# A change to a kernel

A Trainium2 kernel in raw Bass. Each change is traced through the code before it is run; then its result is given, and at the end why.

## The inputs

From the reference program:

~~~python
kernel_name = 'mk_gnn_preln_d1_gnn_r8_c4ee98'
_drawn_inputs = setup_inputs
def setup_inputs(seed: int=0):
    np.random.seed(seed)
    _w = jnp.asarray
    def _rec_inputs():
        import jax
        import jax.numpy as jnp
        _gk = jax.random.key(seed)
        x = -0.000202 + 1 * jax.random.normal(jax.random.fold_in(_gk, 1), (6250, 128), jnp.float32)
        src = jax.random.randint(jax.random.fold_in(_gk, 2), (200000,), 0, 6250, jnp.int32)
        dst = jnp.minimum((6250 * jax.random.uniform(jax.random.fold_in(_gk, 3), (200000,)) ** 2.0).astype(jnp.int32), 49999)
        _o = jnp.argsort(dst, stable=True)
        src = src[_o]
        dst = dst[_o]
        edge_attr_4 = -0.000107899 + 1.00008 * jax.random.normal(jax.random.fold_in(_gk, 11), (200000, 4), jnp.float32)
        edge_attr_8 = jax.random.uniform(jax.random.fold_in(_gk, 12), (200000, 8), jnp.float32, 0.0, 1)
        return (x, src, dst, edge_attr_4, edge_attr_8)
    x, src, dst, edge_attr_4, edge_attr_8 = _rec_inputs()
    def _L0_gnn_setup():
        import jax, jax.numpy as jnp
        import numpy as np
        MUL = 32
        N_NODES = 6250
        N_EDGES = 100000
        R3 = np.sqrt(3.0).astype(np.float32)
        key = jax.random.key(seed)
        ks = jax.random.split(key, 12)
        inp = {}
        inp['node_feats'] = jax.random.normal(ks[0], (N_NODES, 4 * MUL), dtype=jnp.float32)
        inp['edge_attrs'] = jax.random.normal(ks[1], (N_EDGES, 4), dtype=jnp.float32)
        inp['edge_feats'] = jax.random.uniform(ks[2], (N_EDGES, 8), dtype=jnp.float32)
        inp['edge_index'] = jax.random.randint(ks[3], (2, N_EDGES), 0, N_NODES)
        inp['W_up_s'] = jax.random.normal(ks[4], (MUL, MUL), dtype=jnp.float32)
        inp['W_up_v'] = jax.random.normal(ks[5], (MUL, MUL), dtype=jnp.float32)
        inp['A1'] = jax.random.normal(ks[6], (8, 64), dtype=jnp.float32) / np.sqrt(8.0)
        inp['b1'] = jnp.zeros((64,), dtype=jnp.float32)
        inp['A2'] = jax.random.normal(ks[7], (64, 64), dtype=jnp.float32) / np.sqrt(64.0)
        inp['b2'] = jnp.zeros((64,), dtype=jnp.float32)
        inp['A3'] = jax.random.normal(ks[8], (64, 4 * MUL), dtype=jnp.float32) * (10.0 * np.sqrt(6.0 / (64 + 4 * MUL)))
        inp['W_out_s'] = jax.random.normal(ks[9], (2 * MUL, MUL), dtype=jnp.float32)
        inp['W_out_v'] = jax.random.normal(ks[10], (2 * MUL, MUL), dtype=jnp.float32)
        return inp
    _L0_gnn_all = _L0_gnn_setup()
    _L0_gnn_in = {k: v for k, v in _L0_gnn_all.items() if k in ('W_up_s', 'W_up_v', 'A1', 'b1', 'A2', 'b2', 'A3', 'W_out_s', 'W_out_v')}
    del _L0_gnn_all
    return {'x': x, 'src': src, 'dst': dst, 'edge_attr_4': edge_attr_4, 'edge_attr_8': edge_attr_8, 'L0_gnn_W_up_s': _L0_gnn_in['W_up_s'], 'L0_gnn_W_up_v': _L0_gnn_in['W_up_v'], 'L0_gnn_A1': _L0_gnn_in['A1'], 'L0_gnn_b1': _L0_gnn_in['b1'], 'L0_gnn_A2': _L0_gnn_in['A2'], 'L0_gnn_b2': _L0_gnn_in['b2'], 'L0_gnn_A3': _L0_gnn_in['A3'], 'L0_gnn_W_out_s': _L0_gnn_in['W_out_s'], 'L0_gnn_W_out_v': _L0_gnn_in['W_out_v']}
def setup_inputs(seed=0):
    import zlib
    import numpy as np
    out = dict(_drawn_inputs(seed))
    spreads = {'L0_gnn_b1': (0.0, 0.1), 'L0_gnn_b2': (0.0, 0.1)}
    factors = {}
    for name, (base, spread) in spreads.items():
        noise = np.random.default_rng([zlib.crc32(name.encode()), seed]).standard_normal(out[name].shape)
        drawn = base * np.exp(spread * noise) if base else spread * noise
        out[name] = jnp.asarray(drawn.astype(out[name].dtype))
    for name, factor in factors.items():
        out[name] = (out[name] * factor).astype(out[name].dtype)
    return out
~~~

## The kernel

This version passes the check below. Parts that the changes do not touch are left out, as marked.

~~~python
from contextlib import ExitStack
import numpy as np
import concourse.bass as bass
from concourse import mybir
F32, I32 = mybir.dt.float32, mybir.dt.int32
ALU, ACT, AX = mybir.AluOpType, mybir.ActivationFunctionType, mybir.AxisListType
P = 128
MUL = 32
F = 4 * MUL
HID = 64
EF = 8
N_NODES, N_EDGES = 6250, 200000
NT = -(-N_NODES // P)
NPAD = NT * P
CT = 7
NCH = NT // CT
PIECES = [(0, 4), (4, 3)]
GROUP = 2 * P
QT = 4
QUADS = 4
OW = QT
TILES = QT * QUADS
BLOCK = TILES * P
BODY = 2
QB = BODY * QUADS
NJ = -(-N_EDGES // (BLOCK * BODY))
NB = NJ * BODY
NW = NB * BLOCK // GROUP
HT = TILES // 2
EPAD = NB * BLOCK
W = 32
GP = 112
XW = NPAD + W
MAX_ROUNDS = NPAD // W + 1
PICK_SLOT = QT * QB - 1
PICK_STEPS = 6
PICK_BLOCKS = [NT * c // PICK_STEPS for c in range(PICK_STEPS + 1)]
SLOTS = 2
MSG_SLOTS = 4
HOT_SLOTS = 4
OCTS = QB // 2
CH = 2 * F
WINDOW_LAG = 2 * OW
EPS = 1e-5
MLP_HALF = HT * P // 2
MLP_WEIGHT_LOADS = 2 * 5
OUT_WEIGHT_LOADS = 2 + 3 * 2
OCT_EDGES = 2 * QT * P
LAST_EDGES = N_EDGES - (NJ - 1) * BODY * BLOCK
MSG_CREDIT = QB
SCATTER_CREDIT = MSG_SLOTS
W_CREDIT = QB
SUMS_CREDIT = 2
TURN_CREDIT = 2
OUT_CREDIT = 2
ADD_CREDIT = 2 * OW
SRC_CREDIT = 16
PICKED_CREDIT = 1
HALF_CREDIT = 2
def quad_tiles(p):
    o, half = divmod(p, 2)
    begins = [o * OCT_EDGES + w * GROUP + half * P for w in range(OW)]
    return sum(b < LAST_EDGES for b in begins)
def quad_gathers(p):
    return QT - 1 if QT * (p + 1) - 1 == PICK_SLOT else QT
def gnn_layer_kernel(nc, x, xT, src, dst, dst_groups, picks, attr, efT, Wus, Wuv, A1, b1, A2, b2, A3, Wos, Wov, outT):
    table = nc.dram_tensor("node_table", (NPAD, F), F32, kind="Internal").ap()
    starts_dram = nc.dram_tensor("window_starts", (1, NW), F32, kind="Internal").ap()
    spans_dram = nc.dram_tensor("window_spans", (1, NW), F32, kind="Internal").ap()
    ctx = ExitStack()
    with ctx:
        def sb(name, shape, dt=F32):
            return ctx.enter_context(nc.sbuf_tensor(name, shape, dt))
        def pb(name, shape):
            return ctx.enter_context(nc.psum_tensor(name, shape, F32))
        def sem(name):
            return ctx.enter_context(nc.semaphore(name))
# ... lines 78 to 82 left out
        a3_bd = sb("a3_bd", [2 * HID, 2 * F])
        b1_sb = sb("b1_sb", [2 * HID, 1])
        b2_sb = sb("b2_sb", [2 * HID, 1])
# ... lines 86 to 106 left out
        scaled_eps = sb("scaled_eps", [P, 1])
        std = sb("std", [P, NT])
        rstd = sb("rstd", [P, NT])
        rows = sb("rows", [P, QT * QB, F])
        msgs = sb("msgs", [P, MSG_SLOTS, QT, 2, F])
        onehot = sb("onehot", [P, HOT_SLOTS, HT, 4, W])
        rel = sb("rel", [P, HT])
        sums = sb("sums", [P, 2, CH + F])
        sums_t = sb("sums_t", [P, 2, 2, P])
        h1 = sb("h1", [2 * HID, 2, MLP_HALF])
        h2 = sb("h2", [2 * HID, BODY, 2, MLP_HALF])
        ef_in = sb("ef_in", [2 * EF, BODY, 2 * MLP_HALF])
        attr_in = sb("attr_in", [P, BODY, TILES * 4])
        dst_in = sb("dst_in", [P, BODY, TILES], I32)
        picks_in = sb("picks_in", [P, P], I32)
        node_i = sb("node_i", [P, NT], I32)
        src_in = sb("src_in", [P, BODY, TILES], I32)
        x_sb = sb("x_sb", [P, NT, F])
# ... lines 125 to 129 left out
        ps2 = pb("ps2", [P, 1, 512])
# ... lines 131 to 159 left out
        table_stored = sem("table_stored")
# ... lines 161 to 166 left out
        round_step = sem("round_step")
        ef_loaded = [sem(f"ef_loaded{b}") for b in range(BODY)]
        attr_loaded = [sem(f"attr_loaded{b}") for b in range(BODY)]
        src_loaded = [sem(f"src_loaded{b}") for b in range(BODY)]
        gathered = [sem(f"gathered{p}") for p in range(QB)]
        src_again = sem("src_again")
        picks_loaded = sem("picks_loaded")
        pick_ready = sem("pick_ready")
        pick_used = sem("pick_used")
        picked = sem("picked")
        slots_claimed = sem("slots_claimed")
        l1_done = sem("l1_done")
        h1_ready = sem("h1_ready")
        l2_done = sem("l2_done")
        h2_ready = sem("h2_ready")
        w_ready = sem("w_ready")
        msgs_ready = sem("msgs_ready")
        rel_ready = sem("rel_ready")
        eq_ready = sem("eq_ready")
        onehot_ready = sem("onehot_ready")
        scatter_done = sem("scatter_done")
        sums_copied = sem("sums_copied")
        sums_turned = sem("sums_turned")
        turned_copied = sem("turned_copied")
        out_ready = sem("out_ready")
        window_added = sem("window_added")
        out_stored = sem("out_stored")
        round_sems = [round_step, *ef_loaded, *attr_loaded, *src_loaded, *gathered, src_again, picks_loaded, pick_ready, pick_used, picked, slots_claimed, l1_done, h1_ready, l2_done,
                      h2_ready, w_ready, msgs_ready, rel_ready, eq_ready, onehot_ready, scatter_done, sums_copied, sums_turned, turned_copied, out_ready,
                      window_added]
        with nc.Block() as block:
# ... lines 198 to 412 left out
        with nc.Fori(0, rounds):
            with nc.Block() as block:
                @block.sync
                def _(sp):
                    def load_ef(j, b):
                        sp.dma_start(ef_in[:, b, :], efT[bass.ds(j * BODY + b, 1), :, :].rearrange("a p n -> (a p) n")
                                     ).then_inc(ef_loaded[b], 16)
                    def load_attr(j, b):
                        n = bass.ds(j * BODY + b, 1)
                        sp.dma_start(attr_in[:, b, :], attr[n, :, :].rearrange("a p n -> (a p) n")).then_inc(attr_loaded[b], 16)
                        sp.dma_start(dst_in[:, b, :], dst[n, :, :].rearrange("a p n -> (a p) n")).then_inc(attr_loaded[b], 16)
                    def load_src(j, b):
                        sp.dma_start(src_in[:, b, :], src[bass.ds(j * BODY + b, 1), :, :].rearrange("a p n -> (a p) n")
                                     ).then_inc(src_loaded[b], 16)
                    def load_picks(j):
                        sp.dma_start(picks_in[:, :], picks[bass.ds(j, 1), :].broadcast_to([P, P])).then_inc(picks_loaded, 16)
                    load_picks(0)
                    for b in range(BODY):
                        sp.sem_inc(src_loaded[b], SRC_CREDIT)
                    for b in range(BODY):
                        load_ef(0, b)
                        load_attr(0, b)
                    sp.wait_ge(pick_ready, PICK_STEPS)
                    load_picks(1)
                    with sp.Fori(0, NJ - 1) as j:
                        for b in range(BODY):
                            last_quad = b * QUADS + QUADS - 1
                            sp.wait_ge(gathered[last_quad], j * 16 * quad_gathers(last_quad) + 16 * quad_gathers(last_quad))
                            load_src(j + 1, b)
                            sp.wait_ge(l1_done, j * 2 * BODY + 2 * b + 2)
                            load_ef(j + 1, b)
                            sp.wait_ge(onehot_ready, j * 2 * BODY + 2 * b + 2)
                            load_attr(j + 1, b)
                        sp.wait_ge(pick_ready, j * PICK_STEPS + 2 * PICK_STEPS)
                        load_picks(j + 2)
                    for p in range(QB):
                        sp.wait_ge(gathered[p], (NJ - 1) * 16 * quad_gathers(p) + 16 * quad_tiles(p))
                    for b in range(BODY):
# ... lines 451 to 453 left out
                def _(pool):
                    pool.wait_ge(table_stored, 16 * NCH * len(PIECES))
                    def gather(j, p, tiles=QT):
# ... lines 457 to 461 left out
                        for t in range(tiles):
                            at = QT * k + t
                            pool.indirect_dma_start(
                                out=rows[:, QT * p + t, :], out_offset=None, in_=table,
                                in_offset=bass.IndirectOffsetOnAxis(ap=src_in[:, b, at:at + 1], axis=0),
                            ).then_inc(gathered[p], 16)
                    with pool.Fori(0, NJ - 1) as j:
                        for p in range(QB):
                            gather(j, p, quad_gathers(p))
                    for p in range(QB):
                        gather(NJ - 1, p, quad_tiles(p))
                    for p in range(QB):
                        pool.wait_ge(gathered[p], (NJ - 1) * 16 * quad_gathers(p) + 16 * quad_tiles(p))
                    pool.dma_reset()
                @block.scalar
                def _(act):
# ... lines 478 to 481 left out
                    def silu_1(j, o):
                        m = j * OCTS + o
                        act.wait_ge(l1_done, m + 1)
                        act.wait_ge(l2_done, m + 1)
                        act.activation(h1[:, o % 2, :], ps1[:, 0, :], ACT.Silu, bias=b1_sb[:, 0:1]).then_inc(h1_ready, 1)
                    def silu_2(j, o):
                        m = j * OCTS + o
                        b, h = divmod(o, 2)
                        act.wait_ge(l2_done, m + 1 + HALF_CREDIT)
                        act.wait_ge(w_ready, j * QB + 2 * o + 2)
                        act.activation(h2[:, b, h, :], ps2[:, 0, :], ACT.Silu, bias=b2_sb[:, 0:1]).then_inc(h2_ready, 1)
                    def copy_sums(j, o, picks=True):
                        act.wait_ge(scatter_done, j * QB + 2 * o + 2 + SCATTER_CREDIT)
                        act.wait_ge(sums_turned, j * OCTS + o + 1)
                        cols = CH + F if picks and o < PICK_STEPS // 2 else CH
                        if cols > CH:
                            act.wait_ge(picked, j * 2 + (1 if o == 2 else 0) + PICKED_CREDIT)
                        act.activation(sums[:, o % 2, 0:cols], pss[:, o % 2, 0:cols], ACT.Copy).then_inc(sums_copied, 1)
                    def copy_turned(j, o):
                        act.wait_ge(sums_turned, j * OCTS + o + 1 + TURN_CREDIT)
                        act.wait_ge(out_ready, j * OCTS + o + 1)
                        act.activation(sums_t[:, o % 2], pst.rearrange("p (k n) -> p k n", k=2),
                                       ACT.Copy).then_inc(turned_copied, 1)
                    def iteration(j, first=False, last=False):
                        for o in range(OCTS):
                            ahead = (j, o + 2) if o + 2 < OCTS else (j + 1, o + 2 - OCTS)
                            before = not (first and o == 0)
                            if before:
                                copy_sums(j, o - 1, not last)
                            if not (last and o + 2 >= OCTS):
                                silu_1(*ahead)
                            if before:
                                copy_turned(j, o - 1)
                            if not (last and o + 2 >= OCTS):
                                silu_2(*ahead)
                    for o in range(2):
                        silu_1(0, o)
# ... lines 519 to 521 left out
                    with act.Fori(1, NJ - 1) as j:
                        iteration(j)
                    iteration(NJ - 1, last=True)
                    copy_sums(NJ - 1, OCTS - 1, False)
                    copy_turned(NJ - 1, OCTS - 1)
                @block.vector
                def _(dve):
                    dve.sem_inc(msgs_ready, MSG_CREDIT)
# ... lines 530 to 544 left out
                            start_now[:, bass.ds(j * 2 * QB + g * OW, OW)].unsqueeze(1).broadcast_to([P, 2, OW]),
                            ALU.subtract).then_inc(rel_ready, 1)
                    def equal(j, g):
                        dve.wait_ge(rel_ready, j * 4 + g + 1)
                        dve.tensor_tensor(eq, iota_ps.unsqueeze(1).broadcast_to([P, HT, W]),
                                          rel[:, :].unsqueeze(2).broadcast_to([P, HT, W]),
                                          ALU.is_equal).then_inc(eq_ready, 1)
                    def scale(j, g):
                        b, h = divmod(g, 2)
                        dve.wait_ge(eq_ready, j * 4 + g + 1)
                        dve.tensor_tensor(
                            onehot[:, g, :, :, :],
                            eq.unsqueeze(2).broadcast_to([P, HT, 4, W]),
                            attr_in[:, b, h * 4 * HT:(h + 1) * 4 * HT].rearrange("p (t c) -> p t c", c=4)
                            .unsqueeze(3).broadcast_to([P, HT, 4, W]),
                            ALU.mult).then_inc(onehot_ready, 1)
                    def pick_blocks(j, c):
                        if c == 0:
                            dve.wait_ge(picks_loaded, j * 16 + 16)
                        n = slice(PICK_BLOCKS[c], PICK_BLOCKS[c + 1])
                        nt = PICK_BLOCKS[c + 1] - PICK_BLOCKS[c]
                        dve.tensor_tensor(pick[:, n, :], picks_in[:, :].unsqueeze(1).broadcast_to([P, nt, P]),
                                          node_ps[:, n].unsqueeze(2).broadcast_to([P, nt, P]),
                                          ALU.is_equal).then_inc(pick_ready, 1)
                    def place_picked(j, n):
                        dve.wait_ge(sums_copied, j * OCTS + 2 + n + SUMS_CREDIT)
                        dve.wait_ge(picked, j * 2 + n + PICKED_CREDIT)
                        so_far = rows[:, PICK_SLOT, :] if n else sums[:, 1, CH:CH + F]
                        dve.tensor_tensor(rows[:, PICK_SLOT, :], so_far, sums[:, 0, CH:CH + F],
                                          ALU.add).then_inc(picked, 1)
                        if n:
                            dve.wait_ge(picked, j * 2 + 2 + PICKED_CREDIT)
                    def messages(j, p, tiles):
                        dve.wait_ge(gathered[p], j * 16 * quad_gathers(p) + 16 * tiles)
                        dve.wait_ge(w_ready, j * QB + p + 1 + W_CREDIT)
                        dve.wait_ge(scatter_done, j * QB + p + 1)
                        g = rows[:, QT * p:QT * (p + 1), :].rearrange("p t (c u) -> p t c u", c=4)
                        m = msgs[:, p % MSG_SLOTS].rearrange("p t k (c u) -> p t k c u", c=4)
                        w = psw[:, p % SLOTS]
                        dve.tensor_tensor(m[:, :, :, 0, :], g[:, :, 0, :].unsqueeze(2).broadcast_to([P, QT, 2, MUL]),
# ... lines 585 to 589 left out
                    def add_window(j, n):
                        o, i = divmod(n, OW)
                        (start,) = nc.values_load_multi_w_load_instructions(
                            start_at[0:1, bass.ds(j * 2 * QB + n, 1)], engines=[mybir.EngineType.DVE],
                            min_val=0, max_val=NPAD,
                            skip_runtime_bounds_check_because="the round's first steps clamp the starts")[1]
                        if i == 0:
                            dve.wait_ge(out_ready, j * OCTS + o + 1 + OUT_CREDIT)
                        dve.wait_ge(window_added, j * 2 * QB + n + ADD_CREDIT)
                        at = xT_sb[:, bass.ds(start, W)]
                        dve.tensor_tensor(at, at, pso[:, i * W:(i + 1) * W], ALU.add).then_inc(window_added, 1)
                    def iteration(j, first=False, last=False):
                        for p in range(QB):
                            g = p // 2 + 1
                            ahead = (j + g // 4, g % 4) if not (last and 2 * g >= QB) else None
                            n = 2 * p - WINDOW_LAG
                            if p % 2 == 0 and not (first and n < 0):
                                for i in range(OW):
                                    add_window(j, n + i)
                            if not last and p in (QB - 3, QB - 1):
                                place_picked(j, (p - QB + 3) // 2)
                            messages(j, p, quad_tiles(p) if last else quad_gathers(p))
                            if not last and 1 <= p <= PICK_STEPS:
                                dve.wait_ge(pick_used, j * PICK_STEPS + p)
                                pick_blocks(j + 1, p - 1)
                            if ahead and p % 2 == 0:
                                relative(*ahead)
                                equal(*ahead)
                            elif ahead:
                                scale(*ahead)
# ... lines 620 to 625 left out
                    with dve.Fori(1, NJ - 1) as j:
                        iteration(j)
                    iteration(NJ - 1, last=True)
                    for n in range(2 * QB - WINDOW_LAG, 2 * QB):
                        add_window(NJ - 1, n)
                @block.tensor
                def _(pe):
# ... lines 633 to 648 left out
                    def layer_3(j, p):
                        o, half = divmod(p, 2)
                        b, h = divmod(o, 2)
                        pe.wait_ge(h2_ready, j * OCTS + o + 1 + HALF_CREDIT)
                        pe.wait_ge(msgs_ready, j * QB + p - 1 + MSG_CREDIT)
                        for i in range(2):
                            last = nc.tensor.matmul(
                                psw[:, p % SLOTS, 2 * i:2 * i + 2].rearrange("p b c d e -> p (b c d e)"),
                                h2[:, b, h, (2 * half + i) * P:(2 * half + i + 1) * P], a3_bd[:, :], start=True, stop=True)
                        last.then_inc(w_ready, 1)
                    def scatter(j, p):
                        o, half = divmod(p, 2)
# ... lines 661 to 664 left out
                        for c in range(4):
                            for w in range(OW):
# ... lines 667 to 670 left out
                                else:
                                    moving = m[:, 1, :].rearrange("p (k u) -> p k u", k=4)[:, 0:c + 1:c, :]
                                    to = acc.rearrange("p (k u) -> p k u", k=8)[:, 3 + c:8:4 - c, :]
                                last = nc.tensor.matmul(to, onehot[:, o, QT * half + w, c, :], moving,
                                                        start=(half == 0 and c == 0), stop=(half == 1 and c == 3),
                                                        skip_group_check=True)
                        last.then_inc(scatter_done, 1)
                    def pick_rows(j, p):
                        pe.wait_ge(pick_ready, j * PICK_STEPS + p + 1)
                        o = p // 2
                        for t in range(PICK_BLOCKS[p], PICK_BLOCKS[p + 1]):
                            last = nc.tensor.matmul(pss[:, o % 2, CH:CH + F], pick[:, t, :], tab_sb[:, t, :],
                                                    start=False, stop=(p % 2 == 1 and t == PICK_BLOCKS[p + 1] - 1),
                                                    skip_group_check=True)
                        last.then_inc(pick_used, 1)
                    def turn(j, o):
                        pe.wait_ge(sums_copied, j * OCTS + o + 1 + SUMS_CREDIT)
                        pe.wait_ge(window_added, j * 2 * QB + OW * o + ADD_CREDIT)
                        pe.wait_ge(turned_copied, j * OCTS + o + TURN_CREDIT)
                        for k in range(2):
                            last = nc.tensor.transpose(pst[:, k * P:(k + 1) * P], sums[:, o % 2, k * P:(k + 1) * P],
                                                       identity[:, :])
                        last.then_inc(sums_turned, 1)
                    def project(j, o):
                        pe.wait_ge(turned_copied, j * OCTS + o + 1 + TURN_CREDIT)
                        for k in range(2):
                            last = nc.tensor.matmul(pso, w_out[:, k, :], sums_t[:, o % 2, k, :],
                                                    start=(k == 0), stop=(k == 1))
                        last.then_inc(out_ready, 1)
                    def iteration(j, first=False, last=False):
                        for p in range(QB):
                            o, half = divmod(p, 2)
                            ahead = (j, o + 2) if o + 2 < OCTS else (j + 1, o + 2 - OCTS)
                            if p + 1 < QB:
                                layer_3(j, p + 1)
                            elif not last:
                                layer_3(j + 1, 0)
                            if half == 1 and not (first and o == 0):
                                project(j, o - 1)
                            if not (last and o + 2 >= OCTS):
                                (layer_1, layer_2)[half](*ahead)
                            if half == 0 and not (first and o == 0):
                                turn(j, o - 1)
                            if half == 0:
                                scatter(j, p)
                            if not last and p < PICK_STEPS:
                                pick_rows(j, p)
                            if half == 1:
                                scatter(j, p)
# ... lines 720 to 725 left out
                    with pe.Fori(1, NJ - 1) as j:
                        iteration(j)
                    iteration(NJ - 1, last=True)
                    turn(NJ - 1, OCTS - 1)
                    project(NJ - 1, OCTS - 1)
            first_sem, last_sem = round_sems[0].num, round_sems[-1].num
            assert last_sem - first_sem == len(round_sems) - 1
            nc.all_engine_barrier(sems_to_clear=range(first_sem, last_sem + 1))
        with nc.Block() as block:
            @block.sync
            def _(sp):
                sp.dma_start(outT, xT_sb[:, 0:NPAD]).then_inc(out_stored, 16)
                sp.wait_ge(out_stored, 16)
FEATURES = np.concatenate([np.arange(MUL)] + [MUL + 3 * np.arange(MUL) + i for i in range(3)])
WEIGHT_COLUMNS = np.concatenate([MUL * k + np.arange(MUL) for k in (0, 2, 1, 3)])
def kernel(x, src, dst, edge_attr_4, edge_attr_8, L0_gnn_W_up_s, L0_gnn_W_up_v, L0_gnn_A1, L0_gnn_b1, L0_gnn_A2,
# ... lines 742 to 744 left out
    x, src, dst = np.asarray(x), np.asarray(src), np.asarray(dst)
    attr, ef = np.asarray(edge_attr_4), np.asarray(edge_attr_8)
    pad = EPAD - N_EDGES
    x_pad = np.pad(x, ((0, NPAD - N_NODES), (0, 0)))
    dst_pad = np.pad(dst, (0, pad), mode="edge")
    octs = lambda a: a.reshape(NB, OCTS // BODY, OW, 2, P, -1).transpose(0, 1, 3, 2, 4, 5)
    tiles = lambda a: np.ascontiguousarray(octs(a).reshape(NB, TILES, P, -1).transpose(0, 2, 1, 3).reshape(NB, P, -1))
    senders = tiles(np.pad(src, (0, pad)))
    picks = senders.reshape(NJ, BODY, P, TILES)[:, PICK_SLOT // TILES, :, PICK_SLOT % TILES]
    arrays = {
        "x": x_pad,
        "xT": np.ascontiguousarray(x_pad[:, FEATURES].T),
        "src": senders,
        "picks": np.pad(picks, ((0, 1), (0, 0))),
        "dst": tiles(dst_pad),
        "dst_groups": dst_pad.reshape(GP, NW // GP, GROUP),
        "attr": tiles(np.pad(attr, ((0, pad), (0, 0)))),
        "efT": np.ascontiguousarray(octs(np.pad(ef, ((0, pad), (0, 0)))).reshape(NB, TILES // 2, 2, P, EF)
                                    .transpose(0, 2, 4, 1, 3).reshape(NB, 2 * EF, BLOCK // 2)),
        "Wus": np.asarray(L0_gnn_W_up_s),
        "Wuv": np.asarray(L0_gnn_W_up_v),
        "A1": np.asarray(L0_gnn_A1),
# ... lines 767 to 774 left out
    args = {n: nc.dram_tensor(f"in_{n}", a.shape, mybir.dt.from_np(a.dtype), kind="ExternalInput").ap()
            for n, a in arrays.items()}
    outT = nc.dram_tensor("out_T", (F, NPAD), F32, kind="ExternalOutput").ap()
# ... lines 778 to 784 left out
~~~

## The check

Each version is built for the chip and then run in the instruction-level simulator with its race detector on. The run must end, and the outputs must be finite and agree with the reference within bounds. A version can fail by a data race, a semaphore race, a deadlock, NaN or inf, wrong values, a read of memory that it has not written, or a refusal by the build. The simulator fills memory that was never written with NaN and refuses most reads of bytes that still belong to an earlier tile.

## Change 1, to the kernel above

~~~diff
--- before.py
+++ after.py
@@ -21,18 +21,26 @@
 OW = QT
 TILES = QT * QUADS
 BLOCK = TILES * P
-BODY = 2
+BODY = 4
 QB = BODY * QUADS
-NJ = -(-N_EDGES // (BLOCK * BODY))
-NB = NJ * BODY
+NB = -(-N_EDGES // (BLOCK * 2)) * 2
+NJ = -(-NB // BODY)
+NBP = NJ * BODY
+LAST_QUADS = (NB - (NJ - 1) * BODY) * QUADS
+LAST_OCTS = LAST_QUADS // 2
+RING = 2 * QUADS
+HBUF = 2
 NW = NB * BLOCK // GROUP
 HT = TILES // 2
-EPAD = NB * BLOCK
+EPAD = NBP * BLOCK
 W = 32
 GP = 112
 XW = NPAD + W
 MAX_ROUNDS = NPAD // W + 1
-PICK_SLOT = QT * QB - 1
+PICK_SLOT = QT * RING - 1
+SINGLE_SLOT = PICK_SLOT + 1
+SINGLE_PART = P // BODY
+PICKS = QB // RING
 PICK_STEPS = 6
 PICK_BLOCKS = [NT * c // PICK_STEPS for c in range(PICK_STEPS + 1)]
 SLOTS = 2
@@ -47,9 +55,9 @@
 OUT_WEIGHT_LOADS = 2 + 3 * 2
 OCT_EDGES = 2 * QT * P
 LAST_EDGES = N_EDGES - (NJ - 1) * BODY * BLOCK
-MSG_CREDIT = QB
+MSG_CREDIT = RING
 SCATTER_CREDIT = MSG_SLOTS
-W_CREDIT = QB
+W_CREDIT = RING
 SUMS_CREDIT = 2
 TURN_CREDIT = 2
 OUT_CREDIT = 2
@@ -62,8 +70,12 @@
     begins = [o * OCT_EDGES + w * GROUP + half * P for w in range(OW)]
     return sum(b < LAST_EDGES for b in begins)
 def quad_gathers(p):
-    return QT - 1 if QT * (p + 1) - 1 == PICK_SLOT else QT
-def gnn_layer_kernel(nc, x, xT, src, dst, dst_groups, picks, attr, efT, Wus, Wuv, A1, b1, A2, b2, A3, Wos, Wov, outT):
+    if p == QB - 1:
+        return QT - 2
+    return QT - 1 if p % RING == RING - 1 else QT
+def quad_slot(p):
+    return QT * (p % RING) + (1 if p == QB - 1 else 0)
+def gnn_layer_kernel(nc, x, xT, src, dst, dst_groups, picks, singles, attr, efT, Wus, Wuv, A1, b1, A2, b2, A3, Wos, Wov, outT):
     table = nc.dram_tensor("node_table", (NPAD, F), F32, kind="Internal").ap()
     starts_dram = nc.dram_tensor("window_starts", (1, NW), F32, kind="Internal").ap()
     spans_dram = nc.dram_tensor("window_spans", (1, NW), F32, kind="Internal").ap()
@@ -107,17 +119,18 @@
         scaled_eps = sb("scaled_eps", [P, 1])
         std = sb("std", [P, NT])
         rstd = sb("rstd", [P, NT])
-        rows = sb("rows", [P, QT * QB, F])
+        rows = sb("rows", [P, SINGLE_SLOT + 1, F])
         msgs = sb("msgs", [P, MSG_SLOTS, QT, 2, F])
         onehot = sb("onehot", [P, HOT_SLOTS, HT, 4, W])
         rel = sb("rel", [P, HT])
         sums = sb("sums", [P, 2, CH + F])
         sums_t = sb("sums_t", [P, 2, 2, P])
         h1 = sb("h1", [2 * HID, 2, MLP_HALF])
-        h2 = sb("h2", [2 * HID, BODY, 2, MLP_HALF])
+        h2 = sb("h2", [2 * HID, HBUF, 2, MLP_HALF])
         ef_in = sb("ef_in", [2 * EF, BODY, 2 * MLP_HALF])
         attr_in = sb("attr_in", [P, BODY, TILES * 4])
         dst_in = sb("dst_in", [P, BODY, TILES], I32)
+        list_in = sb("list_in", [1, P], I32)
         picks_in = sb("picks_in", [P, P], I32)
         node_i = sb("node_i", [P, NT], I32)
         src_in = sb("src_in", [P, BODY, TILES], I32)
@@ -170,6 +183,9 @@
         src_loaded = [sem(f"src_loaded{b}") for b in range(BODY)]
         gathered = [sem(f"gathered{p}") for p in range(QB)]
         src_again = sem("src_again")
+        list_loaded = sem("list_loaded")
+        singles_claimed = sem("singles_claimed")
+        singles_gathered = [sem(f"singles_gathered{b}") for b in range(BODY)]
         picks_loaded = sem("picks_loaded")
         pick_ready = sem("pick_ready")
         pick_used = sem("pick_used")
@@ -191,7 +207,7 @@
         out_ready = sem("out_ready")
         window_added = sem("window_added")
         out_stored = sem("out_stored")
-        round_sems = [round_step, *ef_loaded, *attr_loaded, *src_loaded, *gathered, src_again, picks_loaded, pick_ready, pick_used, picked, slots_claimed, l1_done, h1_ready, l2_done,
+        round_sems = [round_step, *ef_loaded, *attr_loaded, *src_loaded, *gathered, src_again, list_loaded, singles_claimed, *singles_gathered, picks_loaded, pick_ready, pick_used, picked, slots_claimed, l1_done, h1_ready, l2_done,
                       h2_ready, w_ready, msgs_ready, rel_ready, eq_ready, onehot_ready, scatter_done, sums_copied, sums_turned, turned_copied, out_ready,
                       window_added]
         with nc.Block() as block:
@@ -424,8 +440,35 @@
                     def load_src(j, b):
                         sp.dma_start(src_in[:, b, :], src[bass.ds(j * BODY + b, 1), :, :].rearrange("a p n -> (a p) n")
                                      ).then_inc(src_loaded[b], 16)
+                    def load_list(j):
+                        sp.dma_start(list_in[:, :], singles[bass.ds(j, 1), :]).then_inc(list_loaded, 16)
+                    def claim_singles(j):
+                        sp.wait_ge(list_loaded, j * 16 + 16)
+                        sp.sem_inc(singles_claimed, 1)
+                        sp.wait_ge(msgs_ready, j * QB + MSG_CREDIT)
+                        sp.sem_inc(singles_claimed, 1)
+                    def gather_singles(b):
+                        e0 = b * SINGLE_PART
+                        nodes = nc.values_load_multi_w_load_instructions(
+                            list_in[0:1, e0:e0 + SINGLE_PART], engines=[mybir.EngineType.SP], min_val=0, max_val=NPAD - 1,
+                            skip_runtime_bounds_check_because="the senders are node numbers")[1]
+                        for e, node in enumerate(nodes, e0):
+                            sp.dma_start(rows[e:e + 1, SINGLE_SLOT, :], table[bass.ds(node, 1), :]
+                                         ).then_inc(singles_gathered[b], 16)
+                    def load_block(j, b):
+                        last_quad = b * QUADS + QUADS - 1
+                        sp.wait_ge(gathered[last_quad], j * 16 * quad_gathers(last_quad) + 16 * quad_gathers(last_quad))
+                        load_src(j + 1, b)
+                        sp.wait_ge(l1_done, j * OCTS + 2 * b + 2)
+                        load_ef(j + 1, b)
+                        sp.wait_ge(onehot_ready, j * OCTS + 2 * b + 2)
+                        load_attr(j + 1, b)
+                    def next_picks(j, i):
+                        sp.wait_ge(pick_ready, (j * PICKS + i + 2) * PICK_STEPS)
+                        load_picks(j * PICKS + i + 2)
                     def load_picks(j):
                         sp.dma_start(picks_in[:, :], picks[bass.ds(j, 1), :].broadcast_to([P, P])).then_inc(picks_loaded, 16)
+                    load_list(0)
                     load_picks(0)
                     for b in range(BODY):
                         sp.sem_inc(src_loaded[b], SRC_CREDIT)
@@ -434,17 +477,19 @@
                         load_attr(0, b)
                     sp.wait_ge(pick_ready, PICK_STEPS)
                     load_picks(1)
+                    sp.wait_ge(table_stored, 16 * NCH * len(PIECES))
                     with sp.Fori(0, NJ - 1) as j:
+                        claim_singles(j)
                         for b in range(BODY):
-                            last_quad = b * QUADS + QUADS - 1
-                            sp.wait_ge(gathered[last_quad], j * 16 * quad_gathers(last_quad) + 16 * quad_gathers(last_quad))
-                            load_src(j + 1, b)
-                            sp.wait_ge(l1_done, j * 2 * BODY + 2 * b + 2)
-                            load_ef(j + 1, b)
-                            sp.wait_ge(onehot_ready, j * 2 * BODY + 2 * b + 2)
-                            load_attr(j + 1, b)
-                        sp.wait_ge(pick_ready, j * PICK_STEPS + 2 * PICK_STEPS)
-                        load_picks(j + 2)
+                            gather_singles(b)
+                            if b == BODY - 1:
+                                load_list(j + 1)
+                            if b > 0:
+                                load_block(j, b - 1)
+                            if b == RING // QUADS:
+                                next_picks(j, 0)
+                        load_block(j, BODY - 1)
+                        next_picks(j, 1)
                     for p in range(QB):
                         sp.wait_ge(gathered[p], (NJ - 1) * 16 * quad_gathers(p) + 16 * quad_tiles(p))
                     for b in range(BODY):
@@ -462,13 +507,13 @@
                         for t in range(tiles):
                             at = QT * k + t
                             pool.indirect_dma_start(
-                                out=rows[:, QT * p + t, :], out_offset=None, in_=table,
+                                out=rows[:, quad_slot(p) + t, :], out_offset=None, in_=table,
                                 in_offset=bass.IndirectOffsetOnAxis(ap=src_in[:, b, at:at + 1], axis=0),
                             ).then_inc(gathered[p], 16)
                     with pool.Fori(0, NJ - 1) as j:
                         for p in range(QB):
                             gather(j, p, quad_gathers(p))
-                    for p in range(QB):
+                    for p in range(LAST_QUADS):
                         gather(NJ - 1, p, quad_tiles(p))
                     for p in range(QB):
                         pool.wait_ge(gathered[p], (NJ - 1) * 16 * quad_gathers(p) + 16 * quad_tiles(p))
@@ -489,13 +534,14 @@
                         b, h = divmod(o, 2)
                         act.wait_ge(l2_done, m + 1 + HALF_CREDIT)
                         act.wait_ge(w_ready, j * QB + 2 * o + 2)
-                        act.activation(h2[:, b, h, :], ps2[:, 0, :], ACT.Silu, bias=b2_sb[:, 0:1]).then_inc(h2_ready, 1)
+                        act.activation(h2[:, b % HBUF, h, :], ps2[:, 0, :], ACT.Silu, bias=b2_sb[:, 0:1]).then_inc(h2_ready, 1)
                     def copy_sums(j, o, picks=True):
                         act.wait_ge(scatter_done, j * QB + 2 * o + 2 + SCATTER_CREDIT)
                         act.wait_ge(sums_turned, j * OCTS + o + 1)
-                        cols = CH + F if picks and o < PICK_STEPS // 2 else CH
+                        k = o % (RING // 2)
+                        cols = CH + F if picks and k < PICK_STEPS // 2 else CH
                         if cols > CH:
-                            act.wait_ge(picked, j * 2 + (1 if o == 2 else 0) + PICKED_CREDIT)
+                            act.wait_ge(picked, (j * PICKS + o // (RING // 2)) * 2 + (1 if k == 2 else 0) + PICKED_CREDIT)
                         act.activation(sums[:, o % 2, 0:cols], pss[:, o % 2, 0:cols], ACT.Copy).then_inc(sums_copied, 1)
                     def copy_turned(j, o):
                         act.wait_ge(sums_turned, j * OCTS + o + 1 + TURN_CREDIT)
@@ -503,16 +549,16 @@
                         act.activation(sums_t[:, o % 2], pst.rearrange("p (k n) -> p k n", k=2),
                                        ACT.Copy).then_inc(turned_copied, 1)
                     def iteration(j, first=False, last=False):
-                        for o in range(OCTS):
+                        for o in range(LAST_OCTS if last else OCTS):
                             ahead = (j, o + 2) if o + 2 < OCTS else (j + 1, o + 2 - OCTS)
                             before = not (first and o == 0)
                             if before:
                                 copy_sums(j, o - 1, not last)
-                            if not (last and o + 2 >= OCTS):
+                            if not (last and o + 2 >= LAST_OCTS):
                                 silu_1(*ahead)
                             if before:
                                 copy_turned(j, o - 1)
-                            if not (last and o + 2 >= OCTS):
+                            if not (last and o + 2 >= LAST_OCTS):
                                 silu_2(*ahead)
                     for o in range(2):
                         silu_1(0, o)
@@ -522,8 +568,8 @@
                     with act.Fori(1, NJ - 1) as j:
                         iteration(j)
                     iteration(NJ - 1, last=True)
-                    copy_sums(NJ - 1, OCTS - 1, False)
-                    copy_turned(NJ - 1, OCTS - 1)
+                    copy_sums(NJ - 1, LAST_OCTS - 1, False)
+                    copy_turned(NJ - 1, LAST_OCTS - 1)
                 @block.vector
                 def _(dve):
                     dve.sem_inc(msgs_ready, MSG_CREDIT)
@@ -545,15 +591,15 @@
                             start_now[:, bass.ds(j * 2 * QB + g * OW, OW)].unsqueeze(1).broadcast_to([P, 2, OW]),
                             ALU.subtract).then_inc(rel_ready, 1)
                     def equal(j, g):
-                        dve.wait_ge(rel_ready, j * 4 + g + 1)
+                        dve.wait_ge(rel_ready, j * OCTS + g + 1)
                         dve.tensor_tensor(eq, iota_ps.unsqueeze(1).broadcast_to([P, HT, W]),
                                           rel[:, :].unsqueeze(2).broadcast_to([P, HT, W]),
                                           ALU.is_equal).then_inc(eq_ready, 1)
                     def scale(j, g):
                         b, h = divmod(g, 2)
-                        dve.wait_ge(eq_ready, j * 4 + g + 1)
+                        dve.wait_ge(eq_ready, j * OCTS + g + 1)
                         dve.tensor_tensor(
-                            onehot[:, g, :, :, :],
+                            onehot[:, g % HOT_SLOTS, :, :, :],
                             eq.unsqueeze(2).broadcast_to([P, HT, 4, W]),
                             attr_in[:, b, h * 4 * HT:(h + 1) * 4 * HT].rearrange("p (t c) -> p t c", c=4)
                             .unsqueeze(3).broadcast_to([P, HT, 4, W]),
@@ -566,19 +612,22 @@
                         dve.tensor_tensor(pick[:, n, :], picks_in[:, :].unsqueeze(1).broadcast_to([P, nt, P]),
                                           node_ps[:, n].unsqueeze(2).broadcast_to([P, nt, P]),
                                           ALU.is_equal).then_inc(pick_ready, 1)
-                    def place_picked(j, n):
-                        dve.wait_ge(sums_copied, j * OCTS + 2 + n + SUMS_CREDIT)
-                        dve.wait_ge(picked, j * 2 + n + PICKED_CREDIT)
+                    def place_picked(j, i, n):
+                        dve.wait_ge(sums_copied, j * OCTS + i * RING // 2 + 2 + n + SUMS_CREDIT)
+                        dve.wait_ge(picked, (j * PICKS + i) * 2 + n + PICKED_CREDIT)
                         so_far = rows[:, PICK_SLOT, :] if n else sums[:, 1, CH:CH + F]
                         dve.tensor_tensor(rows[:, PICK_SLOT, :], so_far, sums[:, 0, CH:CH + F],
                                           ALU.add).then_inc(picked, 1)
                         if n:
-                            dve.wait_ge(picked, j * 2 + 2 + PICKED_CREDIT)
-                    def messages(j, p, tiles):
+                            dve.wait_ge(picked, (j * PICKS + i) * 2 + 2 + PICKED_CREDIT)
+                    def messages(j, p, tiles, singles):
                         dve.wait_ge(gathered[p], j * 16 * quad_gathers(p) + 16 * tiles)
+                        if singles:
+                            for b in range(BODY):
+                                dve.wait_ge(singles_gathered[b], j * 16 * SINGLE_PART + 16 * SINGLE_PART)
                         dve.wait_ge(w_ready, j * QB + p + 1 + W_CREDIT)
                         dve.wait_ge(scatter_done, j * QB + p + 1)
-                        g = rows[:, QT * p:QT * (p + 1), :].rearrange("p t (c u) -> p t c u", c=4)
+                        g = rows[:, quad_slot(p):quad_slot(p) + QT, :].rearrange("p t (c u) -> p t c u", c=4)
                         m = msgs[:, p % MSG_SLOTS].rearrange("p t k (c u) -> p t k c u", c=4)
                         w = psw[:, p % SLOTS]
                         dve.tensor_tensor(m[:, :, :, 0, :], g[:, :, 0, :].unsqueeze(2).broadcast_to([P, QT, 2, MUL]),
@@ -599,19 +648,20 @@
                         at = xT_sb[:, bass.ds(start, W)]
                         dve.tensor_tensor(at, at, pso[:, i * W:(i + 1) * W], ALU.add).then_inc(window_added, 1)
                     def iteration(j, first=False, last=False):
-                        for p in range(QB):
+                        for p in range(LAST_QUADS if last else QB):
                             g = p // 2 + 1
-                            ahead = (j + g // 4, g % 4) if not (last and 2 * g >= QB) else None
+                            i, r = divmod(p, RING)
+                            ahead = (j + g // OCTS, g % OCTS) if not (last and 2 * g >= LAST_QUADS) else None
                             n = 2 * p - WINDOW_LAG
                             if p % 2 == 0 and not (first and n < 0):
                                 for i in range(OW):
                                     add_window(j, n + i)
-                            if not last and p in (QB - 3, QB - 1):
-                                place_picked(j, (p - QB + 3) // 2)
-                            messages(j, p, quad_tiles(p) if last else quad_gathers(p))
-                            if not last and 1 <= p <= PICK_STEPS:
-                                dve.wait_ge(pick_used, j * PICK_STEPS + p)
-                                pick_blocks(j + 1, p - 1)
+                            if not last and r in (RING - 3, RING - 1):
+                                place_picked(j, i, (r - RING + 3) // 2)
+                            messages(j, p, quad_tiles(p) if last else quad_gathers(p), not last and p == QB - 1)
+                            if not last and 1 <= r <= PICK_STEPS:
+                                dve.wait_ge(pick_used, (j * PICKS + i) * PICK_STEPS + r)
+                                pick_blocks(j * PICKS + i + 1, r - 1)
                             if ahead and p % 2 == 0:
                                 relative(*ahead)
                                 equal(*ahead)
@@ -626,7 +676,7 @@
                     with dve.Fori(1, NJ - 1) as j:
                         iteration(j)
                     iteration(NJ - 1, last=True)
-                    for n in range(2 * QB - WINDOW_LAG, 2 * QB):
+                    for n in range(2 * LAST_QUADS - WINDOW_LAG, 2 * LAST_QUADS):
                         add_window(NJ - 1, n)
                 @block.tensor
                 def _(pe):
@@ -654,7 +704,7 @@
                         for i in range(2):
                             last = nc.tensor.matmul(
                                 psw[:, p % SLOTS, 2 * i:2 * i + 2].rearrange("p b c d e -> p (b c d e)"),
-                                h2[:, b, h, (2 * half + i) * P:(2 * half + i + 1) * P], a3_bd[:, :], start=True, stop=True)
+                                h2[:, b % HBUF, h, (2 * half + i) * P:(2 * half + i + 1) * P], a3_bd[:, :], start=True, stop=True)
                         last.then_inc(w_ready, 1)
                     def scatter(j, p):
                         o, half = divmod(p, 2)
@@ -671,16 +721,17 @@
                                 else:
                                     moving = m[:, 1, :].rearrange("p (k u) -> p k u", k=4)[:, 0:c + 1:c, :]
                                     to = acc.rearrange("p (k u) -> p k u", k=8)[:, 3 + c:8:4 - c, :]
-                                last = nc.tensor.matmul(to, onehot[:, o, QT * half + w, c, :], moving,
+                                last = nc.tensor.matmul(to, onehot[:, o % HOT_SLOTS, QT * half + w, c, :], moving,
                                                         start=(half == 0 and c == 0), stop=(half == 1 and c == 3),
                                                         skip_group_check=True)
                         last.then_inc(scatter_done, 1)
                     def pick_rows(j, p):
-                        pe.wait_ge(pick_ready, j * PICK_STEPS + p + 1)
+                        i, r = divmod(p, RING)
+                        pe.wait_ge(pick_ready, (j * PICKS + i) * PICK_STEPS + r + 1)
                         o = p // 2
-                        for t in range(PICK_BLOCKS[p], PICK_BLOCKS[p + 1]):
+                        for t in range(PICK_BLOCKS[r], PICK_BLOCKS[r + 1]):
                             last = nc.tensor.matmul(pss[:, o % 2, CH:CH + F], pick[:, t, :], tab_sb[:, t, :],
-                                                    start=False, stop=(p % 2 == 1 and t == PICK_BLOCKS[p + 1] - 1),
+                                                    start=False, stop=(r % 2 == 1 and t == PICK_BLOCKS[r + 1] - 1),
                                                     skip_group_check=True)
                         last.then_inc(pick_used, 1)
                     def turn(j, o):
@@ -698,22 +749,22 @@
                                                     start=(k == 0), stop=(k == 1))
                         last.then_inc(out_ready, 1)
                     def iteration(j, first=False, last=False):
-                        for p in range(QB):
+                        for p in range(LAST_QUADS if last else QB):
                             o, half = divmod(p, 2)
                             ahead = (j, o + 2) if o + 2 < OCTS else (j + 1, o + 2 - OCTS)
-                            if p + 1 < QB:
+                            if p + 1 < (LAST_QUADS if last else QB):
                                 layer_3(j, p + 1)
                             elif not last:
                                 layer_3(j + 1, 0)
                             if half == 1 and not (first and o == 0):
                                 project(j, o - 1)
-                            if not (last and o + 2 >= OCTS):
+                            if not (last and o + 2 >= LAST_OCTS):
                                 (layer_1, layer_2)[half](*ahead)
                             if half == 0 and not (first and o == 0):
                                 turn(j, o - 1)
                             if half == 0:
                                 scatter(j, p)
-                            if not last and p < PICK_STEPS:
+                            if not last and p % RING < PICK_STEPS:
                                 pick_rows(j, p)
                             if half == 1:
                                 scatter(j, p)
@@ -726,8 +777,8 @@
                     with pe.Fori(1, NJ - 1) as j:
                         iteration(j)
                     iteration(NJ - 1, last=True)
-                    turn(NJ - 1, OCTS - 1)
-                    project(NJ - 1, OCTS - 1)
+                    turn(NJ - 1, LAST_OCTS - 1)
+                    project(NJ - 1, LAST_OCTS - 1)
             first_sem, last_sem = round_sems[0].num, round_sems[-1].num
             assert last_sem - first_sem == len(round_sems) - 1
             nc.all_engine_barrier(sems_to_clear=range(first_sem, last_sem + 1))
@@ -747,20 +798,22 @@
     pad = EPAD - N_EDGES
     x_pad = np.pad(x, ((0, NPAD - N_NODES), (0, 0)))
     dst_pad = np.pad(dst, (0, pad), mode="edge")
-    octs = lambda a: a.reshape(NB, OCTS // BODY, OW, 2, P, -1).transpose(0, 1, 3, 2, 4, 5)
-    tiles = lambda a: np.ascontiguousarray(octs(a).reshape(NB, TILES, P, -1).transpose(0, 2, 1, 3).reshape(NB, P, -1))
+    octs = lambda a: a.reshape(NBP, OCTS // BODY, OW, 2, P, -1).transpose(0, 1, 3, 2, 4, 5)
+    tiles = lambda a: np.ascontiguousarray(octs(a).reshape(NBP, TILES, P, -1).transpose(0, 2, 1, 3).reshape(NBP, P, -1))
     senders = tiles(np.pad(src, (0, pad)))
-    picks = senders.reshape(NJ, BODY, P, TILES)[:, PICK_SLOT // TILES, :, PICK_SLOT % TILES]
+    by_quad = senders.reshape(NJ, BODY, P, QUADS, QT).transpose(0, 1, 3, 4, 2).reshape(NJ, QB, QT, P)
+    picks = np.stack([by_quad[:, RING - 1, QT - 1], by_quad[:, QB - 1, QT - 2]], axis=1).reshape(NJ * PICKS, P)
     arrays = {
         "x": x_pad,
         "xT": np.ascontiguousarray(x_pad[:, FEATURES].T),
         "src": senders,
-        "picks": np.pad(picks, ((0, 1), (0, 0))),
+        "picks": picks,
+        "singles": np.ascontiguousarray(by_quad[:, QB - 1, QT - 1]),
         "dst": tiles(dst_pad),
-        "dst_groups": dst_pad.reshape(GP, NW // GP, GROUP),
+        "dst_groups": dst_pad[:NB * BLOCK].reshape(GP, NW // GP, GROUP),
         "attr": tiles(np.pad(attr, ((0, pad), (0, 0)))),
-        "efT": np.ascontiguousarray(octs(np.pad(ef, ((0, pad), (0, 0)))).reshape(NB, TILES // 2, 2, P, EF)
-                                    .transpose(0, 2, 4, 1, 3).reshape(NB, 2 * EF, BLOCK // 2)),
+        "efT": np.ascontiguousarray(octs(np.pad(ef, ((0, pad), (0, 0)))).reshape(NBP, TILES // 2, 2, P, EF)
+                                    .transpose(0, 2, 4, 1, 3).reshape(NBP, 2 * EF, BLOCK // 2)),
         "Wus": np.asarray(L0_gnn_W_up_s),
         "Wuv": np.asarray(L0_gnn_W_up_v),
         "A1": np.asarray(L0_gnn_A1),
~~~

### Trace

1. The hunks in order.
   - Constants: `BODY` 2→4, new `NBP`, `LAST_QUADS`, `LAST_OCTS`, `RING`, `HBUF`, `SINGLE_SLOT`, `PICKS`. `PICK_SLOT` and the credits `MSG_CREDIT`, `W_CREDIT` move to `RING`.
   - `quad_gathers`, `quad_slot`: the last quad gathers 2 tiles and its rows start one slot later.
   - Buffers: `rows` has `SINGLE_SLOT + 1` slots, `h2` has `HBUF` blocks, `list_in` is new. `ef_in`, `attr_in`, `dst_in`, `src_in` grow with `BODY`.
   - Semaphores: `list_loaded`, `singles_claimed`, `singles_gathered[b]`.
   - SP: `load_list`, `claim_singles`, `gather_singles`, `load_block`, `next_picks`, a `table_stored` wait, a new loop body.
   - Pool: `quad_slot`, last loop to `LAST_QUADS`.
   - ACT: `h2[b % HBUF]`, the `picked` wait per pick index, shorter last iteration.
   - DVE: `OCTS` in the counts, `onehot[g % HOT_SLOTS]`, `place_picked(j, i, n)`, a singles wait in `messages`, and `iteration` with `i, r = divmod(p, RING)`.
   - PE: `h2`, `onehot` by modulo, `pick_rows` by `i, r`, shorter last iteration.
   - Host: arrays by `NBP`, `picks` with two rows per iteration, `singles`.

2. Numbers. `BLOCK` = 2048, `NB` = 49 * 2 = 98, `NJ` = 25, `NBP` = 100, `QB` = 16, `OCTS` = 8, `RING` = 8, `LAST_QUADS` = (98 - 96) * 4 = 8, `LAST_OCTS` = 4. `LAST_EDGES` = 200000 - 196608 = 3392. Quad 6 begins at 3072, so `quad_tiles(6)` is 2 (3072, 3328) and `quad_tiles(7)` is 1 (3200). Quads 8 to 15 give 0, so Pool's loop to `LAST_QUADS` loses nothing. `NW` stays 784.

3. Do the ring slots fit? `PICK_SLOT` = 31, `SINGLE_SLOT` = 32, `rows` has 33 slots. Quad 15 starts at 28 + 1 = 29; Pool fills 29 and 30, `place_picked` fills 31, the single copies fill 32. `messages` reads 29 to 32. Quad 7 reads 28 to 31 with 3 gathered and 31 picked. All written under those names.

4. Is slot 32 ordered? The SP copies begin after `sp.wait_ge(msgs_ready, j * QB + MSG_CREDIT)`, which is j*16+8; with the credit of 8 that is all earlier iterations' messages, including the last reader of slot 32. The reader waits `singles_gathered[b]` at (j+1)*16*32 for four b; each b has 32 copies of 16. The full count is required, which the Trainium skill gives as the only value meaning all data landed. `list_in` is reloaded after the last register loads on the same queue. Closed. The registers for 32 loaded node numbers sit on SP; nothing printed settles that count.

5. SBUF growth: `ef_in` 8192 → 16384 bytes per partition, `attr_in` +512, `dst_in` and `src_in` +128 each, `rows` +512, `list_in` +512: about 10 KB. `h2` is unchanged in size. Some of the other allocations are left out, so the total cannot be formed.

6. Credits: `silu_2` writes `h2[:, b % 2, h]` after `w_ready` reaches j*16 + 2o + 2. With credit 8, that is the real count up to j*16 + 2o + 2 - 8, so the layer 3 uses of oct o-4, the former holder, have finished. `onehot` has the same period, 4 octs; `scale` for oct g follows `messages(j, p)`, p = 2g-1, whose wait `scatter_done` ≥ j*QB + p + 1 with credit 4 means quads through 2g-5 are done; the former holder g-4 ends at quad 2g-7. Closed.

7. SP: at j = 0, `next_picks(0, 0)` waits `pick_ready` ≥ 12 and loads picks row 2; `next_picks(0, 1)` waits 18 and loads row 3. Rows 0 and 1 precede the loop. The last j, 23, loads rows 48 and 49, and `picks` has 50. The bounds hold.

8. DVE `iteration`, by hand. The head sets
   `i, r = divmod(p, RING)`
   and then, in the same function,
   `for i in range(OW):` / `add_window(j, n + i)`
   under `if p % 2 == 0 and not (first and n < 0)`. Later come `place_picked(j, i, ...)` and
   `dve.wait_ge(pick_used, (j * PICKS + i) * PICK_STEPS + r)` with `pick_blocks(j * PICKS + i + 1, r - 1)`.
   Does the inner loop overwrite the pick index? It is a plain Python loop in the same scope, so after it `i` is 3.
   - For odd p the loop does not run, so r = 5, 7 in `place_picked` see the right `i`.
   - For even p, r = 2, 4, 6 satisfy `1 <= r <= PICK_STEPS` and use i = 3.

9. The first trip with the value. The call for j = 0 is in the left-out lines; take the lenient reading, `first=True`. n = 2p - 8, so p = 0 and p = 2 skip the window loop. At p = 4, n = 0, the loop runs, i = 3, and the wait is (0 * 2 + 3) * 6 + 4 = 22 instead of 4.

10. Can `pick_used` reach 22 while DVE stands there? It rises only in PE's `pick_rows`, by 1 per quad with p % 8 < 6, each after `pick_ready` ≥ (j * 2 + i) * 6 + r + 1. Before p = 4, the picks of index 0 give 6 `pick_ready` (SP also needs `PICK_STEPS` before its second load), and `pick_blocks(1, 0..2)` at p = 1, 2, 3 give 9. So PE cannot pass its tenth `pick_rows`, and `pick_used` is at most 9. PE is in fact held earlier, at the latest before `layer_3(0, 7)`: `layer_3` waits `msgs_ready` ≥ p - 1 + 8, while DVE has issued messages for quads 0 to 4 only, so `layer_3(0, 7)`, which needs 6 + 8 = 14 against at most 13, never starts. `pick_used` ends near 6.

11. Does any other engine raise `pick_used`? The printed increments are only `last.then_inc(pick_used, 1)`. DVE runs in order, so the wait blocks `pick_blocks`, later `messages`, and hence PE, ACT, SP and Pool. If j = 0 were not called with `first`, p = 2 would already ask (0 + 3) * 6 + 2 = 20, equally out of reach. In the loop from j = 1, p = 2 would ask (2 + 3) * 6 + 2 = 32, where the real count due is 14.

12. PE's own `i, r` in `pick_rows` is not reused by a loop there, and ACT uses `k` and `o // (RING // 2)`. In the ACT count for pick index 1, k = 2, the wait is 2 + 1 + 1 = 4, met by credit 1, two places of index 0 and the first of index 1. That place at p = 13 waits `sums_copied` ≥ 4 + 2 + 2 = 8, reached once octs 0 to 5 are copied. No cycle comes from this part.

13. Weighing. Register pressure on SP and the SBUF total are open but unsupported by any printed line. The overwritten `i` is certain on every schedule: at quad 4 of the first iteration DVE waits for a count of 22 that depends on DVE's own later work. Nothing found earlier in the run gives a race or unwritten read. The run is expected to stop with every engine waiting.

Verdict before the run: it deadlocks (chance of passing: 3 in 100).

### Result

The version deadlocked.

~~~text
DeadlockException: Deadlock detected!
simulate(): machine quiescent with 8 timeline(s) still parked — deadlock:
  Core 0: PE waits for DVE, DVE waits for PE.
  The program has branches, so an instruction said to be still to come may never run.
  Core 0: PE is stuck at I-4199 (EventSemaphore, just before kernel.py:724): msgs_ready (Sem185) is 13 and must be >= 14. DVE I-2408 (EventSemaphore, just before kernel.py:578) adds 8 on each pass of its loop, and DVE is stuck in that loop at I-2512; 40 more instructions would add to it.
  Core 0: DVE is stuck at I-2512 (TensorTensor, kernel.py:612): pick_used (Sem177) is 6 and must be >= 22. PE I-4026 (Matmult, kernel.py:733) adds 1 on each pass of its loop, and PE is stuck in that loop at I-4199; 23 more instructions would add to it.
  Core 0: ACT is stuck at I-2119 (EventSemaphore, just before kernel.py:545): scatter_done (Sem189) is 9 and must be >= 10. PE I-3971 (EventSemaphore) adds 4 on each pass of its loop, and PE is stuck in that loop at I-4199; 40 more instructions would add to it.
  Core 0: PL is stuck at I-1912 (EventSemaphore, just before kernel.py:509): msgs_ready (Sem185) is 13 and must be >= 14. DVE I-2408 (EventSemaphore, just before kernel.py:578) adds 8 on each pass of its loop, and DVE is stuck in that loop at I-2512; 40 more instructions would add to it.
  Core 0: SP is stuck at I-5668 (FusedRegOps, just before kernel.py:438): onehot_ready (Sem188) is 3 and must be >= 4. DVE I-2422 (TensorTensor, kern
~~~

## Trying a fix

Steps 8 to 10 found this fault: the loop over `range(OW)` leaves `i` at 3. The message's DVE line agrees, `pick_used` 6 against 22 = (0 * 2 + 3) * 6 + 4, and its PE line shows the `msgs_ready` wait for 14 at 13. The cut SP line follows from it.

~~~diff
--- before.py
+++ after.py
@@ -655,6 +655,6 @@
                             n = 2 * p - WINDOW_LAG
                             if p % 2 == 0 and not (first and n < 0):
-                                for i in range(OW):
-                                    add_window(j, n + i)
+                                for w in range(OW):
+                                    add_window(j, n + w)
                             if not last and r in (RING - 3, RING - 1):
                                 place_picked(j, i, (r - RING + 3) // 2)
~~~

With `w` for the windows, `i` keeps the pick index, so quad 4 waits for 4 and the pick counts match those of PE and SP. No space or count is added. The open risk is a second fault behind the first: the last iteration loads blocks 98 and 99 and `picks` row 49 without using them, and the left-out waits at the end of SP may not cover those loads. That weighs heavily. Chance of passing: 56 in 100.

The patched version failed with a data race.

~~~text
RaceCondition: Single-core race (core 0)
WRITE(src_in) without proper synchronization with prior op WRITE(src_in) that updates src_loaded2 to 400, but this WRITE only waited on src_loaded2 >= 384. Both are SDMA packets (numbered per (queue, engine) ring, over the whole run, in the order their producers registered them): prior is packets on HWDGE queue of SP (qSPDynamicHW) engines 0,1,2,3,4,5,6,7,8,9,10,11,12,13,14,15 (#3572 on engine 0); current is packets on HWDGE queue of SP (qSPDynamicHW) engines 0,1,2,3,4,5,6,7,8,9,10,11,12,13,14,15 (#3583 on engine 0): same ring (engine 0), but no packet from #3572 up to (not including) #3583 ca [cut]
[cut]
~~~

### A second try, on top of the first

The first fault is gone: the run now reaches the last loads, and a fault hidden behind it shows. `src_loaded2` stands at 400 after the credit of 16 and 24 loads of 16. The earlier write is thus the load of block 98. The last iteration stops at `LAST_QUADS`, so Pool never waits for it, and 384 is the count one load earlier. The later write on SP's queue is likely a reload of `src_in` in the left-out lines; the message is cut after the ring. The repair has to wait on SP for the full count before it. The last `ef_in` and `attr_in` loads of blocks 98 and 99, `list_in` row 24 and `picks` row 49 are also unused, while a further round rewrites their buffers, so the same place waits for all of them.

~~~diff
--- before.py
+++ after.py
@@ -491,4 +491,10 @@
                         load_block(j, BODY - 1)
                         next_picks(j, 1)
+                    for b in range(BODY):
+                        sp.wait_ge(src_loaded[b], NJ * 16)
+                        sp.wait_ge(ef_loaded[b], NJ * 16)
+                        sp.wait_ge(attr_loaded[b], NJ * 32)
+                    sp.wait_ge(list_loaded, NJ * 16)
+                    sp.wait_ge(picks_loaded, NJ * PICKS * 16)
                     for p in range(QB):
                         sp.wait_ge(gathered[p], (NJ - 1) * 16 * quad_gathers(p) + 16 * quad_tiles(p))
~~~

SP issues every counted load before these waits, so none can deadlock: 400 for each source, feature and list count, and 800 for attributes and picks. Each is the whole total, so every unused load has landed before a later write or the clearing of the semaphores. The counts rest on printed loads and the source credit. The remaining risk is a count in left-out lines that still suits the old body, or wrong values. Chance of passing: 77 in 100.

The patched version passed the check.

The pass confirms that both stops are gone. The patched version was not run on a chip. The patch cures both faults. The run shows an unordered load for `src_loaded2` alone; the waits added for features, attributes, list and picks were not tested apart, and those for blocks that the last iteration uses likely add order beyond need. The second try guessed at left-out lines for the reload and for Pool's wait.

## Why change 1 failed

Two rules decide the case. The first is Python scoping: an inner `for` rebinds a name of the same function, so every later use in that pass takes the leftover value. Before the change the head of DVE's `iteration` set no `i`, and nothing after the window loop read one. A chip would hang too (not run): the Trainium skill lists unsatisfiable semaphore waits as a cause of hangs.

The second fault lay behind the first. A later write to a buffer must be ordered after the earlier DMA into it, as by a wait for its full count, made by the writer itself or by a consumer that the writer has waited for. By the Trainium skill's account of DMA ordering, one queue or engine does not supply that order, since only the completion semaphore shows that data has landed. Before the change the last iteration ran all `QB` quads, so both blocks it had loaded were used, and their consumers likely waited for the loads. With `BODY` at 4 and a stop at `LAST_QUADS`, the loop still loads four blocks and the last iteration uses two, so that order is lost for the other two.

The trace in hindsight. The verdict of a deadlock was right. Steps 8 to 10 decided it: they followed `i` through the window loop and predicted the stuck counts. Step 8's "For even p, r = 2, 4, 6 satisfy" and "use i = 3" is too wide: with `first`, p = 2 skips the loop and `i` is 0; step 9 corrects it. Step 9 rested on a left-out call for j = 0, and the count in the message confirms `first=True`. The program was simulated, so the build accepted the register count of step 4 and the SBUF total of step 5.

Step 2's "loses nothing" holds for gathered rows only. It missed that the same cut drops the consumers of two loaded blocks; the second run showed it as a race, and the patched version waits for those loads.

To carry over. When a change introduces a loop-wide index in a Python function that builds instructions, check every inner `for` in that scope for the same name before each later use, and put the leftover value into the semaphore counts. When a change shortens the last iteration, list the loads that no longer have a consumer and find what else waits for them before their buffers are written again.
